# A change to a kernel

A Trainium2 kernel in raw Bass. Each change is traced through the code before it is run; then its result is given, and at the end why.

## The inputs

From the reference program:

~~~python
kernel_name = 'mk_flamingo_gated_d2_seqx_r4_7be636'
~~~

The reference program's inputs, by name, type and shape:

~~~text
x: float32 [16, 112, 256]
ctx_1024: float32 [16, 375, 256]
mask_BxS2_ik0: int32 [16, 375]
g_xattn: float32 [2]
g_ffn: float32 [2]
L0_xattn_ln_t_g: float32 [256]
L0_xattn_ln_t_b: float32 [256]
L0_xattn_ln_a_g: float32 [256]
L0_xattn_ln_a_b: float32 [256]
L0_xattn_Wq: float32 [256, 256]
L0_xattn_bq: float32 [256]
L0_xattn_Wk: float32 [256, 256]
L0_xattn_bk: float32 [256]
L0_xattn_Wv: float32 [256, 256]
L0_xattn_bv: float32 [256]
L0_xattn_ln_p_g: float32 [256]
L0_xattn_ln_p_b: float32 [256]
L0_ffn_router_DE: float32 [256, 8]
L0_ffn_w1_eDF: float32 [8, 256, 704]
L0_ffn_w3_eDF: float32 [8, 256, 704]
L0_ffn_w2_eFD: float32 [8, 704, 256]
L0_ffn_ws1_DF: float32 [256, 704]
L0_ffn_ws3_DF: float32 [256, 704]
L0_ffn_ws2_FD: float32 [704, 256]
L1_xattn_w1_w: float32 [256, 256]
L1_xattn_w1_b: float32 [256]
L1_xattn_w2_w: float32 [256, 512]
L1_xattn_w2_b: float32 [256]
L1_ffn_Wr: float32 [256, 8]
L1_ffn_rb: float32 [8]
L1_ffn_W1: float32 [8, 256, 512]
L1_ffn_W2: float32 [8, 512, 256]
L1_ffn_W3: float32 [8, 256, 512]
L1_ffn_Ws1: float32 [256, 512]
L1_ffn_Ws2: float32 [512, 256]
L1_ffn_Ws3: float32 [256, 512]
~~~

## The kernel

This version passes the check below. Parts that the changes do not touch are left out, as marked.

~~~python
from contextlib import ExitStack
import concourse.bass as bass
from concourse import mybir
F32 = mybir.dt.float32
I32 = mybir.dt.int32
ACT = mybir.ActivationFunctionType
ALU = mybir.AluOpType
AX_X = mybir.AxisListType.X
P = 128
NB, T, S, D = 16, 112, 375, 256
KD = D // P
SJ = 3
# ... lines 13 to 19 left out
E = 8
# ... lines 21 to 23 left out
GT = 4
GN = GT * T
FIRST, LAST = -4, NB + 5
VECTORS, SMALL = 6, 11
class Layer:
    def __init__(self, n, F, K):
        self.n, self.F, self.K = n, F, K
        self.FC = -(-F // P)
        self.tiles = NB * T * K // P + E - 1
        self.halves = -(-F // 512)
        self.FH = F // self.halves
        self.early = NB // GT - n
        self.loop_hi = 4 + (self.tiles - 4) // 4 * 4
    def half(self, c):
        return self.rows(c) <= P // 2
    def rows(self, c):
        return min(P, self.F - c * P)
LAYERS = (Layer(0, 704, 1), Layer(1, 512, 2))
# ... lines 42 to 44 left out
    def take(self, *shape):
        n = 1
        for s in shape:
            n *= s
        for part in self.parts:
            t, a, b = part
            if a + n <= b:
                part[1] = a + n
                v = t[:, a:a + n]
                if len(shape) == 2:
                    v = v.rearrange("p (a b) -> p a b", a=shape[0])
                if len(shape) == 3:
                    v = v.rearrange("p (a b c) -> p a b c", a=shape[0], b=shape[1])
                if len(shape) == 4:
                    v = v.rearrange("p (a b c d) -> p a b c d", a=shape[0], b=shape[1], c=shape[2])
                return v
        raise ValueError("arena is full")
class Count:
    def __init__(self, sem, start=0):
        self.sem, self.start = sem, start
    def at(self, value):
        return value + self.start if self.start else value
class Steps:
    def __init__(self, count):
        self.sem, self.n, self.base = count.sem if count else None, 0, 0
    def one(self):
        self.n += 1
        return 1
    def total(self):
# ... lines 74 to 79 stand in the diff
    return not isinstance(value, int) or value > 0
def upto(value, most):
# ... lines 82 to 84 left out
def tile_of(t, b):
    return t[0:T, bass.ds(b, 1), :].rearrange("p a d -> p (a d)")
def flamingo(nc, x, ctx, mask, g_xattn, g_ffn, ln_t_g, ln_t_b, ln_a_g, ln_a_b, Wq, bq, Wk, bk, Wv, bv, ln_p_g,
# ... lines 88 to 93 left out
    with stack:
        def sb(name, cols, dt=F32):
# ... lines 96 to 101 left out
        xn_rows = [nc.dram_tensor(f"xn_rows{l.n}", [NB, T, D], F32, kind="Internal").ap() for l in LAYERS]
        WCOLS = LAYERS[0].F * 4 * E + LAYERS[0].FC * D * E
        W = sb("expert_weights", WCOLS)
        xs_t = sb("x_stream", NB * D)
        xnT_t = sb("xn_turned", KD * NB * T)
        R = sb("work", 7936)
# ... lines 108 to 110 left out
        ps = stack.enter_context(nc.psum_tensor("ps", [P, 8, 512], F32))
        xs = xs_t[:, :].rearrange("p (b d) -> p b d", b=NB)
        xnT = xnT_t[:, :].rearrange("p (k n) -> p k n", k=KD)
        def expert_views(l):
            n13 = E * 4 * l.F
            gu = W[:, 0:n13].rearrange("p (e m k f) -> p e m k f", e=E, m=2, k=KD)
            back = W[:, n13:n13 + E * l.FC * D].rearrange("p (e c d) -> p e c d", e=E, c=l.FC)
# ... lines 118 to 123 left out
        ident = f.take(P)
        ones = f.take(P)
        before = f.take(T)
# ... lines 127 to 148 left out
        def one_layer(kind, name, l):
            return Count(sem(f"{kind}{l.n}_{name}"))
# ... lines 151 to 154 left out
        A, B = [], []
        for l in LAYERS:
# ... lines 157 to 239 left out
            if l.n == 0:
                m.midT_s = Arena((R, 0, 2688)).take(l.FC, GN)
                sar = Arena((R, 3072, 5888))
# ... lines 243 to 254 left out
            sar = Arena(*spare[0]) if l.n == 0 else Arena((R, 0, 7936), (W, used1, used1 + 4096))
            m.ohc = sar.take(NB * l.K, P)
            m.tab = sar.take(NB * l.K, (2 - l.n) * l.tiles)
            m.oht = m.tab[:, :, 0:l.tiles] if l.n == 0 else sar.take(NB * l.K, l.tiles)
            early = m.ohc.rearrange("p n c -> p (n c)")
            (m.sel, m.eq, m.oh0, m.oh1, m.both, m.acc, m.acc2, m.tot, m.rank) = (
                early[:, j * NB * E:(j + 1) * NB * E].rearrange("p (b e) -> p b e", e=E) for j in range(9))
            m.mx = sar.take(NB)
            m.lk, m.lw = sar.take(2, NB), sar.take(2, NB)
            m.rev = sar.take(E)
            m.thr = sar.take(14)
            m.cmp = sar.take(E, 14)
# ... lines 267 to 272 stand in the diff
            m.pad_i = sar.take(l.tiles).bitcast(I32)
            m.colf = sar.take(P)
            m.tcmp = sar.take(l.tiles, E)
            m.dest = sar.take(NB * l.K)
            m.rev_i, m.thr_i, m.tile_i, m.dest_i = (sar.take(n).bitcast(I32) for n in (E, 14, l.tiles, NB * l.K))
# ... lines 278 to 294 left out
            m.iota_done = one_layer("f", "iota_done", l)
            m.up_copied = one_layer("f", "up_copied", l)
            m.disp_sel = one_layer("f", "disp_sel", l)
            m.ranks_read = one_layer("f", "ranks_read", l)
# ... lines 299 to 301 left out
            m.gate_ready = one_layer("f", "gate_ready", l)
            m.own_dve = one_layer("f", "own_dve", l)
# ... lines 304 to 309 stand in the diff
                m.midT_d = one_layer("f", "midT_d", l)
            else:
# ... lines 312 to 317 left out
            m.gate_done = both_layers("f_gate_done", l, NB // GT * l0.FC)
# ... lines 319 to 352 left out
        def load_expert(eng, l, e4, s):
# ... lines 354 to 356 left out
            back = W[:, E * 4 * l.F:E * (4 * l.F + l.FC * D)]
            for m_, w in ((0, g_w), (1, u_w)):
                src = w.rearrange("e d f -> (e d) f")[bass.ds(e4 * (D // 4), D), :].rearrange("(k p) f -> p k f", p=P)
                eng.dma_start(gu[:, bass.ds(e4 + 2 * m_, 2)], src).then_inc(s.sem, 16)
            full = l.F // P
            rows = b_w.rearrange("e f d -> (e f) d")
# ... lines 363 to 369 left out
        DMAS = [3 + (l.F % P > 0) for l in LAYERS]
        def attention_left(eng, l):
            a = A[l.n]
            eng.wait_ge(a.final_read.sem, a.final_read.at(NB))
            eng.wait_ge(a.logits_ready.sem, a.logits_ready.at(NB))
            eng.wait_ge(a.xnT_ready.sem, a.xnT_ready.at(NB))
# ... lines 376 to 386 left out
        def load_shared(eng, l):
# ... lines 388 to 391 left out
            for k_, w in ((0, g_w), (1, u_w)):
                rows = w.rearrange("(k p) f -> p k f", p=P)
# ... lines 394 to 407 left out
        def _(sp):
# ... lines 409 to 411 left out
            def ctx_load(l, b):
# ... lines 413 to 423 left out
                rows = ctx[b].rearrange("(p j) d -> p (j d)", j=SJ)
# ... lines 425 to 501 left out
            def back(j, u):
                if due(j - 3):
                    sp.wait_ge(m.fin_ready.sem, m.fin_ready.at(j - 3))
                src = yg[1][0:2 * NB * T, :].rearrange("(k n) d -> n k d", k=2)[bass.ds(j * T, T)]
                sp.dma_start(m.fin[0:T, u], src).then_inc(fin_in[u].sem, 16)
# ... lines 507 to 519 left out
        def _(act):
# ... lines 521 to 552 left out
            def attention(l):
                a = A[l.n]
                def body(i, u):
# ... lines 556 to 624 left out
                    if has(b):
                        act.wait_ge(a.router_done.sem, a.router_done.at(b + 1))
                        nc.scalar.activation(tile_of(logits, b), ps[0:T, 3, 264:264 + E], ACT.Copy,
                                             scale=1.0 if l.n == 0 else SCALE).then_inc(a.logits_ready.sem, 1)
# ... lines 629 to 641 left out
            def first_chunk(l, c):
                m = B[l.n]
                r = l.rows(c)
                act.wait_ge(m.gate_done.sem, m.gate_done.at(c + 1))
                if c > 1:
                    act.wait_ge(m.mid_ready.sem, m.mid_ready.at(c - 1))
                nc.scalar.activation(m.silu_s[c % 2][0:r], ps[0:r, 0, 0:GN], ACT.Silu).then_inc(m.silu_ready.sem, 1)
                if l.half(c):
                    up = ps[r:2 * r, 0, 0:GN]
                else:
                    act.wait_ge(m.up_done.sem, m.up_done.at(c + 1))
                    up = ps[0:r, 1, 0:GN]
                nc.scalar.copy(m.midT_s[0:r, c], up).then_inc(m.up_copied.sem, 1)
            def gates(l):
                m = B[l.n]
                act.wait_ge(m.lk_ready.sem, m.lk_ready.at(1))
                nc.scalar.activation(token_w[0:T].rearrange("p b k -> p k b")[:, 0:l.K], m.lw[0:T, 0:l.K], ACT.Sigmoid
                                     ).then_inc(m.gate_ready.sem, 1)
            def shared(l, late=False):
                a, m = A[l.n], B[l.n]
                def group(g):
                    for c in range(l.FC):
                        n = g * l.FC + c
                        r = l.rows(c)
                        act.wait_ge(m.gate_done.sem, m.gate_done.at(n + 1))
                        if due(n - 1):
                            act.wait_ge(m.mid_ready.sem, m.mid_ready.at(n - 1))
                        nc.scalar.activation(m.silu_s[c % 2][0:r], ps[0:r, c % 2, 0:GN], ACT.Silu
                                             ).then_inc(m.silu_ready.sem, 1)
                        if g == 1 or late:
                            if l.half(c):
                                up = ps[r:2 * r, c % 2, 0:GN]
                            else:
# ... lines 675 to 687 stand in the diff
                m = B[l.n]
                C1 = 4
# ... lines 690 to 698 stand in the diff
                            if h == 0:
                                if due(i * l.halves):
                                    act.wait_ge(m.rmid_ready.sem, m.rmid_ready.at(i * l.halves))
                            if l.n == 0 and h == 0 and isinstance(i, int) and i == 0:
                                act.wait_ge(m.slots_ready.sem, m.slots_ready.at(1))
# ... lines 704 to 710 stand in the diff
                            act.wait_ge(m.rout_done.sem, m.rout_done.at(i))
                        nc.scalar.copy(m.midT[:, 0:C1], ps[:, 5, :].rearrange("p (c t) -> p c t", c=C1)
                                       ).then_inc(m.midT_a.sem, 1)
                turn(0, 0)
                run_tiles(act, l, body, 0)
            setup(LAYERS[0])
            attention(LAYERS[0])
            shared(LAYERS[0])
            routed(LAYERS[0])
            act.wait_ge(B[0].rout_done.sem, B[0].rout_done.at(LAYERS[0].tiles))
# ... lines 721 to 727 left out
        def _(pe):
            mm = nc.tensor.matmul
# ... lines 730 to 787 left out
            def attention(l):
                a = A[l.n]
                def body(i, u):
# ... lines 791 to 804 left out
                    if isinstance(i, int) and due(upto(i - 5, NB)):
                        pe.wait_ge(a.xnT_ready.sem, a.xnT_ready.at(upto(i - 5, NB)))
# ... lines 807 to 832 left out
                    if has(b):
# ... lines 834 to 840 left out
                        for k in range(KD):
                            ins = mm(ps[0:T, 7, 0:D], a.crossT[:, k], w[:, k], start=(k == 0), stop=(k == KD - 1))
                        ins.then_inc(a.final_done.sem, 1)
                    b, v = i - 1, (u - 1) % 4
                    if has(b):
# ... lines 846 to 848 left out
                        for k in range(KD):
                            for j in range(SJ):
# ... lines 851 to 856 stand in the diff
                    if due(upto(i + 2, NB)):
                        pe.wait_ge(a.q_ready.sem, a.q_ready.at(upto(i + 2, NB)))
                    if isinstance(i, int) and due(upto(b, NB)):
                        pe.wait_ge(a.logits_ready.sem, a.logits_ready.at(upto(b, NB)))
                    if has(b):
                        pe.wait_ge(a.xnT_ready.sem, a.xnT_ready.at(b + 1))
                        for k in range(KD):
                            ins = mm(ps[0:T, 3, 264:264 + E], xnT[:, k, b * T:(b + 1) * T], route_w[l.n][:, k], start=(k == 0),
# ... lines 865 to 898 left out
            def first_chunk(l, c):
                a, m = A[l.n], B[l.n]
                r = l.rows(c)
                if c == 0:
                    pe.wait_ge(m.shared_in.sem, m.shared_in.at(32 + 32 * l.half(l.FC - 1)))
                    pe.wait_ge(a.kT_ready.sem, a.kT_ready.at(NB))
                    pe.wait_ge(a.xnT_ready.sem, a.xnT_ready.at(GT))
                else:
                    pe.wait_ge(m.silu_ready.sem, m.silu_ready.at(c))
                    pe.wait_ge(m.up_copied.sem, m.up_copied.at(c))
# ... lines 909 to 911 left out
                for half, done in ((0, m.gate_done), (1, m.up_done)):
# ... lines 913 to 915 left out
                    ins.then_inc(done.sem, 1)
            def both(l, g, c, bank):
                m = B[l.n]
                r = l.rows(c)
                for k in range(KD):
                    ins = mm(ps[0:2 * r, bank, 0:GN], m.ws_mix[:, k], xnT[:, k, g * GN:(g + 1) * GN],
                             start=(k == 0), stop=(k == KD - 1))
                ins.then_inc(m.gate_done.sem, 1)
            def ranks(l):
# ... lines 925 to 1012 stand in the diff
                        u = u % 4
                        pe.wait_ge(g_in[u].sem, g_in[u].at(16 * (i // 4 + 1)
# ... lines 1015 to 1024 stand in the diff
                        pe.wait_ge(m.gT_ready.sem, m.gT_ready.at(i + 1))
                        for half, free, done in ((0, m.rsilu_ready, m.rgate_done), (1, m.rmid_ready, m.rup_done)):
                            for h in range(l.halves):
# ... lines 1028 to 1040 stand in the diff
                            if due(i):
                                pe.wait_ge(m.midT_d.sem, m.midT_d.at(i))
                        if due(i - 1):
                            pe.wait_ge(m.y_ready.sem, m.y_ready.at(i - 1))
                        for c in range(l.FC):
                            r = l.rows(c)
                            w = wback[l.n][0:r, bass.ds(e, 1), c, :].rearrange("p a d -> p (a d)")
                            ins = mm(ps[:, 7, 0:D], m.midT[0:r, c], w, start=(c == 0), stop=(c == l.FC - 1))
                        ins.then_inc(m.rout_done.sem, 1)
                    if has(i, l.tiles):
                        pe.wait_ge(m.rmid_ready.sem, m.rmid_ready.at((i + 1) * l.halves))
                        if due(i):
# ... lines 1053 to 1069 stand in the diff
            v_.memset(mv, 1.0).then_inc(init_dve, 1)
            v_.memset(uvar, 1.0).then_inc(init_dve, 1)
            def masks(a):
# ... lines 1073 to 1076 left out
            def weights_before(a):
# ... lines 1078 to 1080 left out
                v_.tensor_tensor(bq_c, bq_c, ps[:, 4, 0:2], ALU.add).then_inc(bias_own, 1)
                v_.tensor_tensor(bk_c, bk_c, ps[:, 4, 2:4], ALU.add).then_inc(bias_own, 1)
# ... lines 1083 to 1099 left out
            def attention(l):
# ... lines 1101 to 1104 left out
                def body(i, u):
# ... lines 1106 to 1112 left out
                    def newton(n):
# ... lines 1114 to 1121 left out
                        else:
                            v_.scalar_tensor_tensor(rstd[:, w1, :] if n == 5 else guess, newt, ROOT[n // 3][1], guess,
                                                    ALU.add, ALU.mult).then_inc(chain.sem, chain.one())
                    newton(0)
                    b, v = i, u
                    if has(b):
# ... lines 1128 to 1130 left out
                        else:
# ... lines 1132 to 1137 left out
                            v_.tensor_tensor_reduce(a.probs[0:T], ps[0:T, 4, 0:S], a.mask_add[0:T, v % 2],
                                                    1.0, -BIG, ALU.add, ALU.max, smax[0:T]).then_inc(own.sem, own.one())
# ... lines 1140 to 1191 left out
                    if has(b) and l.n == 0:
# ... lines 1193 to 1196 left out
                        v_.scalar_tensor_tensor(tile_of(xs, b), a.cross[0:T, w1], rstd[0:T, w1, 3:4], tile_of(xs, b),
                                                ALU.mult, ALU.add).then_inc(a.x_done.sem, 1)
# ... lines 1199 to 1226 left out
                    if l.n == 0:
                        v_.tensor_scalar(uvar[:, 0:5], mv[:, w, 0:5, 1], EPS, None, ALU.add
                                         ).then_inc(own.sem, own.one())
                        v_.tensor_scalar(uvar[:, 5:6], mv[:, w, 5:6, 1], 1.0 + EPS, EPS * EPS, ALU.mult,
                                         ALU.add).then_inc(own.sem, own.one())
                    else:
                        v_.tensor_scalar(uvar, mv[:, w, :, 1], EPS, None, ALU.add).then_inc(own.sem, own.one())
                    dve.wait_ge(own.sem, own.total())
                    v_.tensor_scalar(guess.bitcast(I32), uvar.bitcast(I32), -0.5, float(0x5f1ffff9), ALU.mult,
                                     ALU.add).then_inc(chain.sem, chain.one())
                def final(b, v):
                    dve.wait_ge(a.final_done.sem, a.final_done.at(b + 1))
                    dve.wait_ge(own.sem, own.total())
                    if l.n == 0:
                        if due(b - 1):
                            dve.wait_ge(a.x_done.sem, a.x_done.at(b - 1))
                        v_.scalar_tensor_tensor(a.cross[0:T, v % 2], ps[0:T, 7, 0:D], rinv[0:T, v:v + 1],
                                                a.vbias[0:T], ALU.mult, ALU.add).then_inc(a.final_read.sem, 1)
                    else:
# ... lines 1246 to 1249 left out
                        v_.scalar_tensor_tensor(tile_of(xs, b), ps[0:T, 7, 0:D], rinv[0:T, v:v + 1],
                                                tile_of(xs, b), ALU.mult, ALU.add).then_inc(a.final_read.sem, 1)
                def tail(i, u):
                    b = i + 2
                    if l.n == 1 and has(b):
                        dve.wait_ge(a.xpart_done.sem, a.xpart_done.at(b + 1))
                        dve.wait_ge(a.xb_ready.sem, a.xb_ready.at(b + 1))
                        v_.scalar_tensor_tensor(tile_of(xs, b), ps[0:T, 7, D:2 * D], tanh_a, tile_of(xs, b), ALU.mult,
                                                ALU.add).then_inc(a.xpart_read.sem, 1)
                loop(body)
            def results(l, g):
# ... lines 1261 to 1274 stand in the diff
                def over_e(v):
# ... lines 1276 to 1282 stand in the diff
                for k in range(l.K):
                    oh = (m.oh0, m.oh1)[k]
                    v_.tensor_reduce(m.mx[0:T], m.sel[0:T], AX_X, ALU.max).then_inc(own.sem, own.one())
# ... lines 1286 to 1291 stand in the diff
                    v_.tensor_reduce(m.mx[0:T], m.eq[0:T], AX_X, ALU.max).then_inc(own.sem, own.one())
                    dve.wait_ge(own.sem, own.total())
                    v_.tensor_tensor(oh[0:T], m.eq[0:T], over_e(m.mx[0:T]), ALU.is_equal).then_inc(own.sem, own.one())
                    dve.wait_ge(own.sem, own.total())
                    if k + 1 < l.K:
                        v_.scalar_tensor_tensor(be(m.sel), be(oh), -BIG, be(m.sel), ALU.mult, ALU.add
# ... lines 1298 to 1300 left out
                    v_.tensor_reduce(m.lk[0:T, k], m.acc[0:T], AX_X, ALU.add).then_inc(own.sem, own.one())
                    dve.wait_ge(own.sem, own.total())
                if l.K == 1:
                    v_.tensor_copy(m.both[0:T], m.oh0[0:T]).then_inc(m.disp_sel.sem, 1)
                    v_.tensor_copy(m.lw[0:T, 0], m.lk[0:T, 0]).then_inc(m.lk_ready.sem, 1)
                else:
                    v_.tensor_tensor(m.both[0:T], m.oh0[0:T], m.oh1[0:T], ALU.add).then_inc(m.disp_sel.sem, 1)
# ... lines 1308 to 1313 left out
                v_.tensor_copy(m.colf[0:T], m.col_i[0:T]).then_inc(own.sem, own.one())
                dve.wait_ge(m.disp_pe.sem, m.disp_pe.at(1))
# ... lines 1316 to 1322 stand in the diff
                dve.wait_ge(own.sem, own.total())
                src, dst = m.acc, m.acc2
                d = 1
                while d < NB:
                    v_.tensor_copy(dst[0:T, 0:d], src[0:T, 0:d]).then_inc(own.sem, own.one())
                    v_.tensor_tensor(dst[0:T, d:NB], src[0:T, d:NB], src[0:T, 0:NB - d], ALU.add
# ... lines 1329 to 1337 left out
                v_.tensor_reduce(m.ntile[0:T], m.cmp[0:T], AX_X, ALU.add).then_inc(own.sem, own.one())
# ... lines 1339 to 1343 left out
                while d < E:
                    v_.tensor_copy(c2[0:T, 0:d], c1[0:T, 0:d]).then_inc(own.sem, own.one())
                    v_.tensor_tensor(c2[0:T, d:E], c1[0:T, d:E], c1[0:T, 0:E - d], ALU.add).then_inc(own.sem, own.one())
# ... lines 1347 to 1355 left out
                v_.tensor_tensor(src[0:T], dst[0:T], m.rank[0:T], ALU.add).then_inc(own.sem, own.one())
                dve.wait_ge(own.sem, own.total())
                v_.tensor_tensor(dst[0:T], src[0:T], over_b(c2[0:T]), ALU.add).then_inc(own.sem, own.one())
# ... lines 1359 to 1370 left out
                v_.tensor_reduce(m.texp[0:T], m.tcmp[0:T], AX_X, ALU.add).then_inc(own.sem, own.one())
# ... lines 1372 to 1379 left out
                v_.tensor_scalar(m.padz[0:T], m.tile_no[0:T], 1.0, float(P), ALU.add, ALU.mult).then_inc(own.sem, own.one())
# ... lines 1381 to 1384 left out
                v_.tensor_reduce(m.tlf[0:T], m.oht[0:T], AX_X, ALU.add).then_inc(own.sem, own.one())
# ... lines 1386 to 1394 left out
                if l.n == 0:
                    dve.wait_ge(m.gate_ready.sem, m.gate_ready.at(1))
                    gates = token_w[0:T, :, 0:1].to_broadcast([T, n, l.tiles])
                    v_.tensor_tensor(m.tab[0:T, :, l.tiles:2 * l.tiles], m.oht[0:T], gates, ALU.mult
                                     ).then_inc(own.sem, own.one())
                    dve.wait_ge(own.sem, own.total())
# ... lines 1401 to 1417 stand in the diff
                if l.n == 1:
                    v_.tensor_scalar(m.second, m.slotf, float(NB * T), -float(NB * T), ALU.is_ge, ALU.mult
                                     ).then_inc(own.sem, own.one())
# ... lines 1421 to 1452 stand in the diff
                    if has(i, l.tiles):
                        u = u % 4
# ... lines 1455 to 1460 left out
                        v_.tensor_copy(m.yo[:, u % 2], ps[:, 7, 0:D]).then_inc(m.y_ready.sem, 1)
                def body(i, u):
                    if has(i, l.tiles):
                        for h in range(l.halves):
                            dve.wait_ge(m.rsilu_ready.sem, m.rsilu_ready.at(i * l.halves + h + 1))
                            dve.wait_ge(m.rup_done.sem, m.rup_done.at(i * l.halves + h + 1))
# ... lines 1467 to 1470 left out
                            if l.n == 0:
                                v_.scalar_tensor_tensor(mid, ps[:, 2 + h, 0:l.FH], m.gslot[:, bass.ds(i, 1)], silu,
# ... lines 1473 to 1478 stand in the diff
                        if due(i):
                            dve.wait_ge(m.rout_done.sem, m.rout_done.at(i))
                        v_.tensor_copy(m.midT[:, 4], ps[:, 6, 0:P])
                        r = l.rows(5)
                        v_.tensor_copy(m.midT[0:r, 5], ps[0:r, 6, P:2 * P]).then_inc(m.midT_d.sem, 1)
                run_tiles(dve, l, body, 0)
            masks(A[0])
            attention(LAYERS[0])
# ... lines 1487 to 1499 left out
            def add(j, u):
# ... lines 1501 to 1503 left out
                v_.scalar_tensor_tensor(xt, m.fin[0:T, u, 0], tw[:, 0:1], xt, ALU.mult, ALU.add
                                   ).then_inc(own.sem, own.one())
                dve.wait_ge(own.sem, own.total())
                v_.scalar_tensor_tensor(xt, m.fin[0:T, u, 1], tw[:, 1:2], xt, ALU.mult, ALU.add
                                        ).then_inc(m.fin_ready.sem, 1)
            n = own.n
            with dve.Fori(0, GT * l.early - 3, 4) as r:
                own.base = r
# ... lines 1512 to 1518 stand in the diff
        @block.gpsimd
        def _(pool):
            g_ = nc.gpsimd
            g_.memset(ident, 0.0).then_inc(ident_ready, 1)
            g_.memset(ones, 1.0).then_inc(ident_ready, 1)
            pool.wait_ge(ident_ready, 2)
            g_.affine_select(out=ident, in_=ident, compare_op=ALU.not_equal, fill=1.0, base=0, pattern=[[-1, P]],
# ... lines 1526 to 1555 left out
            def middle(l, g, c, copied):
                m = B[l.n]
                r = l.rows(c)
                pool.wait_ge(m.silu_ready.sem, m.silu_ready.at(g * l.FC + c + 1))
                pool.wait_ge(m.up_copied.sem, m.up_copied.at(copied + c + 1))
                g_.tensor_tensor(m.midT_s[0:r, c], m.silu_s[c % 2][0:r], m.midT_s[0:r, c], ALU.mult
                                 ).then_inc(m.mid_ready.sem, 1)
            def dispatch(l):
                a, m = A[l.n], B[l.n]
                attention_left(pool, l)
                g_.iota(m.rev_i, pattern=[[-1, E]], base=E, channel_multiplier=0).then_inc(m.iota_done.sem, 1)
                g_.iota(m.thr_i, pattern=[[P, 14]], base=0, channel_multiplier=0).then_inc(m.iota_done.sem, 1)
                g_.iota(m.tile_i, pattern=[[1, l.tiles]], base=0, channel_multiplier=0).then_inc(m.iota_done.sem, 1)
                g_.iota(m.dest_i, pattern=[[T, NB], [NB * T, l.K]], base=1, channel_multiplier=1
                        ).then_inc(m.iota_done.sem, 1)
                g_.iota(m.pad_i, pattern=[[P, l.tiles]], base=NB * T * l.K + 1, channel_multiplier=1
                        ).then_inc(m.iota_done.sem, 1)
                g_.iota(m.col_i, pattern=[[1, P]], base=0, channel_multiplier=0).then_inc(m.iota_done.sem, 1)
# ... lines 1574 to 1576 left out
            def routed(l):
# ... lines 1578 to 1580 left out
                rows = xn_rows[l.n].rearrange("b t d -> (b t) d")
# ... lines 1582 to 1638 left out
~~~

## The check

Each version is built for the chip and then run in the instruction-level simulator with its race detector on. The run must end, and the outputs must be finite and agree with the reference within bounds. A version can fail by a data race, a semaphore race, a deadlock, NaN or inf, wrong values, a read of memory that it has not written, or a refusal by the build. The simulator fills memory that was never written with NaN and refuses most reads of bytes that still belong to an earlier tile.

## Change 1, to the kernel above

~~~diff
--- before.py
+++ after.py
@@ -74,6 +74,11 @@
         return self.n if isinstance(self.base, int) else self.base + self.n
 def kv_slot(l, b):
     return b % 4 if l.n == 0 else (4, 6, 7, 5, 0, 1, 2, 3)[b % KV1]
+def read_order(l):
+    return (1, 2, 0, 3) if l.n == 0 else (1, 0, 2, 3)
+def table_bank(part):
+    c = (part + 1) // 2
+    return (c + 1) % 2 + (0 if part % 2 else 2)
 def ups(l, g, c):
     return g * (l.FC - l.half(l.FC - 1)) + c + 1
 def due(value):
@@ -267,6 +272,7 @@
             m.ntile, m.cum, m.cum2 = sar.take(E), sar.take(E), sar.take(E)
             m.posf = sar.take(NB * l.K)
             m.tlf, m.pmf = sar.take(NB * l.K), sar.take(NB * l.K)
+            m.found = sar.take((2 - l.n) * l.tiles)
             m.slotf, m.second = sar.take(l.tiles), sar.take(l.tiles)
             m.tile_no, m.texp = sar.take(l.tiles), sar.take(l.tiles)
             m.padf, m.padz = sar.take(l.tiles), sar.take(l.tiles)
@@ -304,6 +310,7 @@
             m.tab_ready = one_layer("f", "tab_ready", l)
             m.tab_done = one_layer("f", "tab_done", l)
             m.tab_read = one_layer("f", "tab_read", l)
+            m.dest_done = one_layer("f", "dest_done", l)
             m.slots_ready = one_layer("f", "slots_ready", l)
             if l.n == 0:
                 m.late_in = one_layer("f", "late_in", l)
@@ -675,13 +682,14 @@
                                 act.wait_ge(m.up_done.sem, m.up_done.at(ups(l, g, c)))
                                 up = ps[0:r, 2 + c % 2, 0:GN]
                             nc.scalar.copy(m.midT_s[0:r, c], up).then_inc(m.up_copied.sem, 1)
+                        if g == 1 and c == 0:
+                            gates(l)
                 if late:
                     act.wait_ge(m.shared_done.sem, m.shared_done.at(l.early))
                     group(NB // GT - 1)
                     return
                 act.wait_ge(a.cross_done.sem, a.cross_done.at(NB))
                 act.wait_ge(a.final_done.sem, a.final_done.at(NB))
-                gates(l)
                 for g in range(1, l.early):
                     group(g)
             def routed(l):
@@ -690,9 +698,11 @@
                 def turn(i, u):
                     if has(i, l.tiles):
                         act.wait_ge(m.gturn_done.sem, m.gturn_done.at(i + 1))
-                        nc.scalar.copy(m.gT[:, u % 2], ps[:, 4, 0:KD * P].rearrange("p (k t) -> p k t", k=KD)
+                        nc.scalar.copy(m.gT[:, u % 2], ps[:, 2 if i < 2 else 4, 0:KD * P].rearrange("p (k t) -> p k t", k=KD)
                                        ).then_inc(m.gT_ready.sem, 1)
                 def body(i, u):
+                    if i == 0:
+                        turn(1, 1)
                     if has(i, l.tiles):
                         for h in range(l.halves):
                             act.wait_ge(m.rgate_done.sem, m.rgate_done.at(i * l.halves + h + 1))
@@ -704,7 +714,8 @@
                             scale = m.gslot[:, bass.ds(i, 1)] if l.n == 0 else 1.0
                             nc.scalar.activation(m.silu[:, h * l.FH:(h + 1) * l.FH], ps[:, h, 0:l.FH], ACT.Silu, scale=scale
                                                  ).then_inc(m.rsilu_ready.sem, 1)
-                    turn(i + 1, u + 1)
+                    if i > 0:
+                        turn(i + 1, u + 1)
                     if has(i, l.tiles):
                         act.wait_ge(m.mturn_done.sem, m.mturn_done.at(i + 1))
                         if due(i):
@@ -851,6 +862,8 @@
                                 ins = mm(ps[:, 6, k * T:(k + 1) * T], a.kv[0:SR, kv_slot(l, b), j, k * P:(k + 1) * P],
                                          a.pT[0:SR, j], start=(j == 0), stop=(j == SJ - 1))
                         ins.then_inc(a.cross_done.sem, 1)
+                    if i >= NB + 3:
+                        back(l, 0, i - NB - 3)
                     if 0 <= i - DRAIN < l.FC:
                         first_chunk(l, i - DRAIN)
                     b = i - 5
@@ -925,88 +938,101 @@
                 m = B[l.n]
                 pe.wait_ge(m.disp_sel.sem, m.disp_sel.at(1))
                 sel = m.both[0:T].rearrange("p b e -> p (b e)")
-                mm(ps[0:T, 2, 0:NB * E], before[0:T], sel, start=True, stop=True)
+                mm(ps[0:T, 1, 0:NB * E], before[0:T], sel, start=True, stop=True)
                 mm(ps[0:T, 3, 0:NB * E], ones[0:T, 0:T], sel, start=True, stop=True).then_inc(m.disp_pe.sem, 1)
-            def table(l):
+            def table(l, part):
                 m = B[l.n]
-                pe.wait_ge(m.tab_ready.sem, m.tab_ready.at(1))
-                n, cols = NB * l.K, (2 - l.n) * l.tiles
-                for j in range(n):
-                    ins = mm(ps[:, 2, 0:cols], m.ohc[0:T, j], m.tab[0:T, j], start=(j == 0), stop=(j == n - 1))
+                cols, n = (2 - l.n) * l.tiles, 2 * l.FC + (part + 1) // 2
+                if part == 0:
+                    pe.wait_ge(m.tab_ready.sem, m.tab_ready.at(1))
+                if part % 2:
+                    pe.wait_ge(m.silu_ready.sem, m.silu_ready.at(n))
+                else:
+                    pe.wait_ge(m.mid_ready.sem, m.mid_ready.at(n))
+                first = part * NB // 2
+                for j in range(first, first + NB // 2):
+                    ins = mm(ps[:, table_bank(part), 0:cols], m.ohc[0:T, j], m.tab[0:T, j], start=(j == first),
+                             stop=(j == first + NB // 2 - 1))
                 ins.then_inc(m.tab_done.sem, 1)
-            def shared(l, late=False):
+            def back(l, g, c):
                 a, m = A[l.n], B[l.n]
-                if late:
-                    pe.wait_ge(m.rsilu_ready.sem, m.rsilu_ready.at(l.tiles * l.halves))
-                    pe.wait_ge(m.rmid_ready.sem, m.rmid_ready.at(l.tiles * l.halves))
-                    pe.wait_ge(m.gT_ready.sem, m.gT_ready.at(l.tiles))
-                    pe.wait_ge(m.midT_a.sem, m.midT_a.at(l.tiles))
-                    pe.wait_ge(m.y_ready.sem, m.y_ready.at(l.tiles))
-                else:
-                    pe.wait_ge(a.logits_ready.sem, a.logits_ready.at(NB))
+                if c == 0 and g == 0:
                     pe.wait_ge(a.crossT_ready.sem, a.crossT_ready.at(NB))
                     pe.wait_ge(a.final_read.sem, a.final_read.at(NB))
                     pe.wait_ge(m.back_in.sem, m.back_in.at(16 * (DMAS[l.n] - 2)))
-                    pe.wait_ge(a.xnT_ready.sem, a.xnT_ready.at(NB))
-                def back(g, c):
-                    pe.wait_ge(m.mid_ready.sem, m.mid_ready.at(g * l.FC + c + 1))
-                    if c == 0 and g:
-                        pe.wait_ge(m.shared_read.sem, m.shared_read.at(g * GT))
-                    r = l.rows(c)
-                    for j in range(GT):
-                        ins = mm(ps[0:T, 4 + j, 0:D], m.midT_s[0:r, c, j * T:(j + 1) * T], m.ws_back[0:r, c],
-                                 start=(c == 0), stop=(c == l.FC - 1))
-                    if c == l.FC - 1:
-                        ins.then_inc(m.shared_done.sem, 1)
-                def group(g):
+                if c == 0 and g:
+                    pe.wait_ge(m.shared_read.sem, m.shared_read.at(GT * g))
+                pe.wait_ge(m.mid_ready.sem, m.mid_ready.at(g * l.FC + c + 1))
+                r = l.rows(c)
+                for j in range(GT):
+                    ins = mm(ps[0:T, 4 + j, 0:D], m.midT_s[0:r, c, j * T:(j + 1) * T], m.ws_back[0:r, c],
+                             start=(c == 0), stop=(c == l.FC - 1))
+                if c == l.FC - 1:
+                    ins.then_inc(m.shared_done.sem, 1)
+            def chunk(l, g, c):
+                m = B[l.n]
+                n = g * l.FC + c
+                r = l.rows(c)
+                if l.half(c):
+                    pe.wait_ge(m.silu_ready.sem, m.silu_ready.at(n - 1))
+                    pe.wait_ge(m.mid_ready.sem, m.mid_ready.at(n - 1))
+                    both(l, g, c, c % 2)
+                    return
+                for half, bank, free, done in ((0, c % 2, m.silu_ready, m.gate_done),
+                                               (1, 2 + c % 2, m.mid_ready, m.up_done)):
+                    pe.wait_ge(free.sem, free.at(n - 1))
+                    if c == 1 and l.half(l.FC - 1):
+                        pe.wait_ge(m.mid_ready.sem, m.mid_ready.at(n - 1))
+                    if g == 1 and c == 0:
+                        pe.wait_ge(m.silu_ready.sem, m.silu_ready.at(n))
+                        pe.wait_ge(m.up_copied.sem, m.up_copied.at(n))
+                    if g == 1 and c == 1:
+                        pe.wait_ge(m.ranks_read.sem, m.ranks_read.at(2))
+                    part = 2 * c - 3 if half == 0 else 2 * c - 2
+                    if g == 2 and 0 <= part < 2 * l.K:
+                        pe.wait_ge(m.tab_read.sem, m.tab_read.at(part + 1))
+                    pe.nop(nofuse=True)
+                    for k in range(KD):
+                        ins = mm(ps[0:r, bank, 0:GN], m.ws_gu[:, half, k, c * P:c * P + r],
+                                 xnT[:, k, bass.ds(g * GN, GN)], start=(k == 0), stop=(k == KD - 1))
+                    ins.then_inc(done.sem, 1)
+            def shared(l):
+                a, m = A[l.n], B[l.n]
+                for c in range(2, l.FC - 1):
+                    back(l, 0, c)
+                pe.wait_ge(a.logits_ready.sem, a.logits_ready.at(NB))
+                pe.wait_ge(a.xnT_ready.sem, a.xnT_ready.at(NB))
+                last = (0, l.FC - 1)
+                for g in range(1, l.early):
                     for c in range(l.FC):
-                        n = g * l.FC + c
-                        r = l.rows(c)
-                        if l.half(c):
-                            pe.wait_ge(m.silu_ready.sem, m.silu_ready.at(n - 1))
-                            pe.wait_ge(m.mid_ready.sem, m.mid_ready.at(n - 1))
-                            both(l, g, c, c % 2)
-                            back(g, c - 1)
-                            continue
-                        for half, up_bank, free, done in ((0, c % 2, m.silu_ready, m.gate_done),
-                                                          (1, 2 + c % 2, m.mid_ready, m.up_done)):
-                            if due(n - 1):
-                                pe.wait_ge(free.sem, free.at(n - 1))
-                            if c == 1 and l.half(l.FC - 1):
-                                pe.wait_ge(m.mid_ready.sem, m.mid_ready.at(n - 1))
-                            if g == 2 and c == 0 and half == 1:
-                                pe.wait_ge(m.tab_read.sem, m.tab_read.at(1))
-                            if g == 1 and c == 0:
-                                pe.wait_ge(m.silu_ready.sem, m.silu_ready.at(n))
-                                pe.wait_ge(m.up_copied.sem, m.up_copied.at(n))
-                                if half:
-                                    pe.wait_ge(m.ranks_read.sem, m.ranks_read.at(2))
-                            pe.nop(nofuse=True)
-                            for k in range(KD):
-                                ins = mm(ps[0:r, up_bank, 0:GN], m.ws_gu[:, half, k, c * P:c * P + r],
-                                         xnT[:, k, bass.ds(g * GN, GN)], start=(k == 0), stop=(k == KD - 1))
-                            ins.then_inc(done.sem, 1)
-                        if c:
-                            back(g, c - 1)
-                    back(g, l.FC - 1)
-                if not late:
-                    for c in range(l.FC):
-                        back(0, c)
-                        if c == 2:
+                        chunk(l, g, c)
+                        if (g, c) == (1, 0):
                             ranks(l)
-                    for g in range(1, l.early):
-                        group(g)
-                        if g == 1:
-                            table(l)
-                else:
-                    group(NB // GT - 1)
+                        if (g, c) == (l.early - 1, l.FC - 1):
+                            return
+                        if g == 2 and 0 <= 2 * c - 1 < 2 * l.K:
+                            table(l, 2 * c - 1)
+                        back(l, *last)
+                        if g == 2 and 2 * c < 2 * l.K:
+                            table(l, 2 * c)
+                        last = (g, c)
+            def shared_late(l):
+                a, m = A[l.n], B[l.n]
+                pe.wait_ge(m.rsilu_ready.sem, m.rsilu_ready.at(l.tiles * l.halves))
+                pe.wait_ge(m.rmid_ready.sem, m.rmid_ready.at(l.tiles * l.halves))
+                pe.wait_ge(m.gT_ready.sem, m.gT_ready.at(l.tiles))
+                pe.wait_ge(m.midT_a.sem, m.midT_a.at(l.tiles))
+                pe.wait_ge(m.y_ready.sem, m.y_ready.at(l.tiles))
+                g = NB // GT - 1
+                for c in range(l.FC):
+                    chunk(l, g, c)
+                    if c:
+                        back(l, g, c - 1)
+                back(l, g, l.FC - 1)
             def routed(l):
                 m = B[l.n]
                 g_in = (m.g_in0, m.g_in1, m.g_in2, m.g_in3)
-                pe.wait_ge(m.weights_in.sem, m.weights_in.at(16 * DMAS[l.n] * (E - 1 + l.n)))
-                if l.n == 0:
-                    pe.wait_ge(m.late_in.sem, m.late_in.at(16 * DMAS[0]))
-                pe.wait_ge(m.shared_read.sem, m.shared_read.at(GT * l.early))
+                g = l.early - 1
                 C1 = 4
                 def turn(i, u):
                     if has(i, l.tiles):
@@ -1015,10 +1041,13 @@
                                                       if isinstance(i, int) else 4 * (i - u) + 16))
                         if due(i):
                             pe.wait_ge(m.gT_ready.sem, m.gT_ready.at(i))
+                        bank = 2 if i < 2 else 4
                         for k in range(KD):
-                            ins = nc.tensor.transpose(ps[:, 4, k * P:(k + 1) * P], m.g[u][:, k * P:(k + 1) * P], ident)
+                            ins = nc.tensor.transpose(ps[:, bank, k * P:(k + 1) * P], m.g[u][:, k * P:(k + 1) * P], ident)
                         ins.then_inc(m.gturn_done.sem, 1)
                 def body(i, u):
+                    if i == 1:
+                        pe.wait_ge(m.shared_read.sem, m.shared_read.at(GT * g + 1 + read_order(l).index(0)))
                     turn(i + 1, u + 1)
                     if has(i, l.tiles):
                         e = pe.value_load(tile_expert[0:1, bass.ds(i, 1)], min_val=0, max_val=E - 1)
@@ -1028,13 +1057,23 @@
                                 if h == 0:
                                     if due(i * l.halves):
                                         pe.wait_ge(free.sem, free.at(i * l.halves))
+                                    else:
+                                        last_free = (m.silu_ready, m.mid_ready)[half]
+                                        pe.wait_ge(last_free.sem, last_free.at(l.early * l.FC))
+                                        pe.wait_ge(m.gT_ready.sem, m.gT_ready.at(1 + half))
+                                if i == 0 and h == 1:
+                                    pe.wait_ge(m.mid_ready.sem, m.mid_ready.at(l.early * l.FC))
                                 for k in range(KD):
                                     w = wgu[l.n][:, bass.ds(e, 1), half, k, h * l.FH:(h + 1) * l.FH]
                                     ins = mm(ps[:, 2 * half + h, 0:l.FH], m.gT[:, u % 2, k],
                                              w.rearrange("p a f -> p (a f)"), start=(k == 0), stop=(k == KD - 1))
                                 ins.then_inc(done.sem, 1)
+                    if i == 0:
+                        back(l, g, l.FC - 1)
                     if has(i - 1, l.tiles):
                         e = pe.value_load(tile_expert[0:1, bass.ds(i - 1, 1)], min_val=0, max_val=E - 1)
+                        if i == 1:
+                            pe.wait_ge(m.shared_read.sem, m.shared_read.at(GT * l.early))
                         if due(i):
                             pe.wait_ge(m.midT_a.sem, m.midT_a.at(i))
                         if l.FC > C1:
@@ -1053,17 +1092,25 @@
                             pe.wait_ge(m.midT_a.sem, m.midT_a.at(i))
                         for c in range(l.FC):
                             r = l.rows(c)
+                            if i == 0 and c % C1 == 0:
+                                j = read_order(l).index(1 + c // C1)
+                                pe.wait_ge(m.shared_read.sem, m.shared_read.at(GT * g + 1 + j))
                             ins = nc.tensor.transpose(ps[0:r, 5 + c // C1, (c % C1) * P:(c % C1 + 1) * P],
                                                       m.mid[:, c * P:c * P + r], ident)
                         ins.then_inc(m.mturn_done.sem, 1)
+                pe.wait_ge(m.mid_ready.sem, m.mid_ready.at(l.early * l.FC - 1))
                 turn(0, 0)
+                back(l, g, l.FC - 2)
+                pe.wait_ge(m.weights_in.sem, m.weights_in.at(16 * DMAS[l.n] * (E - 1 + l.n)))
+                if l.n == 0:
+                    pe.wait_ge(m.late_in.sem, m.late_in.at(16 * DMAS[0]))
                 run_tiles(pe, l, body, 0)
             for l in LAYERS:
                 setup(l)
                 attention(l)
                 shared(l)
                 routed(l)
-            shared(LAYERS[1], late=True)
+            shared_late(LAYERS[1])
         @block.vector
         def _(dve):
             v_ = nc.vector
@@ -1261,14 +1308,13 @@
                 m = B[l.n]
                 tanh_f = tanh_g[0:T, 2 + l.n:3 + l.n]
                 dve.wait_ge(m.shared_done.sem, m.shared_done.at(g + 1))
-                for j in range(GT):
+                for j in (read_order(l) if g == l.early - 1 else range(GT)):
                     xt = tile_of(xs, g * GT + j)
                     v_.scalar_tensor_tensor(xt, ps[0:T, 4 + j, 0:D], tanh_f, xt, ALU.mult, ALU.add
                                             ).then_inc(m.shared_read.sem, 1)
             def dispatch(l):
                 a, m = A[l.n], B[l.n]
                 own = Steps(m.own_dve)
-                dve.wait_ge(m.iota_done.sem, m.iota_done.at(6))
                 attention_left(dve, l)
                 def be(v):
                     return v[0:T].rearrange("p b e -> p (b e)")
@@ -1276,7 +1322,6 @@
                     return v.unsqueeze(2).to_broadcast([T, NB, E])
                 def over_b(v):
                     return v.unsqueeze(1).to_broadcast([T, NB, E])
-                v_.tensor_copy(m.rev[0:T], m.rev_i[0:T]).then_inc(own.sem, own.one())
                 (v_.tensor_tensor(m.sel[0:T], logits[0:T], over_b(rb_bc[0:T]), ALU.add) if l.n else
                 v_.tensor_copy(m.sel[0:T], logits[0:T])).then_inc(own.sem, own.one())
                 dve.wait_ge(own.sem, own.total())
@@ -1286,6 +1331,9 @@
                     dve.wait_ge(own.sem, own.total())
                     v_.tensor_tensor(m.eq[0:T], m.sel[0:T], over_e(m.mx[0:T]), ALU.is_equal
                                        ).then_inc(own.sem, own.one())
+                    if k == 0:
+                        dve.wait_ge(m.iota_done.sem, m.iota_done.at(6))
+                        v_.tensor_copy(m.rev[0:T], m.rev_i[0:T]).then_inc(own.sem, own.one())
                     dve.wait_ge(own.sem, own.total())
                     v_.tensor_tensor(m.eq[0:T], m.eq[0:T], over_b(m.rev[0:T]), ALU.mult).then_inc(own.sem, own.one())
                     dve.wait_ge(own.sem, own.total())
@@ -1316,7 +1364,7 @@
                 tot = m.tot[0:T]
                 v_.tensor_copy(tot, ps[0:T, 3, 0:NB * E].rearrange("p (b e) -> p b e", b=NB)
                                ).then_inc(m.ranks_read.sem, 1)
-                v_.tensor_copy(m.rank[0:T], ps[0:T, 2, 0:NB * E].rearrange("p (b e) -> p b e", b=NB)
+                v_.tensor_copy(m.rank[0:T], ps[0:T, 1, 0:NB * E].rearrange("p (b e) -> p b e", b=NB)
                                ).then_inc(m.ranks_read.sem, 1)
                 dve.wait_ge(m.ranks_read.sem, m.ranks_read.at(2))
                 v_.tensor_copy(m.acc[0:T], tot).then_inc(own.sem, own.one())
@@ -1401,17 +1449,28 @@
                 v_.tensor_tensor(m.tab[0:T, :, 0:l.tiles], m.oht[0:T], per_slot(m.dest[0:T], l.tiles), ALU.mult
                                  ).then_inc(m.tab_ready.sem, 1)
                 m.dve_steps = own.n
+            def found_part(l, part):
+                m = B[l.n]
+                found = ps[:, table_bank(part), 0:(2 - l.n) * l.tiles]
+                dve.wait_ge(m.tab_done.sem, m.tab_done.at(part + 1))
+                if part == 0:
+                    v_.tensor_copy(m.found, found).then_inc(m.tab_read.sem, 1)
+                else:
+                    dve.wait_ge(m.tab_read.sem, m.tab_read.at(part))
+                    dve.nop(nofuse=True)
+                    v_.tensor_tensor(m.found, m.found, found, ALU.add).then_inc(m.tab_read.sem, 1)
             def slots(l):
                 m = B[l.n]
                 own = Steps(m.own_dve)
                 own.n = m.dve_steps
-                dve.wait_ge(m.tab_done.sem, m.tab_done.at(1))
-                found = ps[:, 2, 0:l.tiles]
+                dve.wait_ge(m.tab_read.sem, m.tab_read.at(2 * l.K))
+                dve.nop(nofuse=True)
+                found = m.found[:, 0:l.tiles]
                 v_.scalar_tensor_tensor(m.padz, found, 0.0, m.padf, ALU.is_equal, ALU.mult).then_inc(own.sem, own.one())
                 if l.n == 0:
                     v_.tensor_scalar(slot_token[:, 0:l.tiles], found, -1.0, 0.0, ALU.add, ALU.max
                                      ).then_inc(own.sem, own.one())
-                    v_.tensor_copy(m.gslot, ps[:, 2, l.tiles:2 * l.tiles]).then_inc(own.sem, own.one())
+                    v_.tensor_copy(m.gslot, m.found[:, l.tiles:2 * l.tiles]).then_inc(own.sem, own.one())
                 else:
                     v_.tensor_scalar(m.slotf, found, -1.0, 0.0, ALU.add, ALU.max).then_inc(own.sem, own.one())
                 dve.wait_ge(own.sem, own.total())
@@ -1421,32 +1480,33 @@
                     dve.wait_ge(own.sem, own.total())
                     v_.tensor_tensor(slot_token[:, 0:l.tiles], m.slotf, m.second, ALU.add).then_inc(own.sem, own.one())
                 v_.scalar_tensor_tensor(slot_dest[:, 0:l.tiles], found, -1.0, m.padz, ALU.add, ALU.add
-                                        ).then_inc(m.tab_read.sem, 1)
-                dve.wait_ge(own.sem, own.total())
-                dve.wait_ge(m.tab_read.sem, m.tab_read.at(1))
+                                        ).then_inc(m.dest_done.sem, 1)
+                dve.wait_ge(own.sem, own.total())
+                dve.wait_ge(m.dest_done.sem, m.dest_done.at(1))
                 dve.nop(nofuse=True).then_inc(m.slots_ready.sem, 1)
-            def shared(l, late=False):
+            def shared(l):
                 m = B[l.n]
-                def middles(g):
+                def middle(g, c):
+                    n = g * l.FC + c
+                    r = l.rows(c)
+                    dve.wait_ge(m.silu_ready.sem, m.silu_ready.at(n + 1))
+                    if (g, c) == (2, 0):
+                        dve.wait_ge(m.shared_done.sem, m.shared_done.at(2))
+                    if not l.half(c):
+                        dve.wait_ge(m.up_done.sem, m.up_done.at(ups(l, g, c)))
+                    up = ps[r:2 * r, c % 2, 0:GN] if l.half(c) else ps[0:r, 2 + c % 2, 0:GN]
+                    v_.tensor_tensor(m.midT_s[0:r, c], m.silu_s[c % 2][0:r], up, ALU.mult
+                                     ).then_inc(m.mid_ready.sem, 1)
+                for g in range(2, l.early):
                     for c in range(l.FC):
-                        n = g * l.FC + c
-                        r = l.rows(c)
-                        dve.wait_ge(m.silu_ready.sem, m.silu_ready.at(n + 1))
-                        if not l.half(c):
-                            dve.wait_ge(m.up_done.sem, m.up_done.at(ups(l, g, c)))
+                        middle(g, c)
                         if c == 0:
-                            dve.wait_ge(m.shared_done.sem, m.shared_done.at(g))
-                        up = ps[r:2 * r, c % 2, 0:GN] if l.half(c) else ps[0:r, 2 + c % 2, 0:GN]
-                        v_.tensor_tensor(m.midT_s[0:r, c], m.silu_s[c % 2][0:r], up, ALU.mult
-                                         ).then_inc(m.mid_ready.sem, 1)
-                if late:
-                    results(l, NB // GT - 1)
-                    return
-                slots(l)
-                results(l, 1)
-                for g in range(2, l.early):
-                    middles(g)
-                    results(l, g)
+                            results(l, g - 1)
+                        for part in (2 * c - 1, 2 * c):
+                            if g == 2 and 0 <= part < 2 * l.K:
+                                found_part(l, part)
+                                if part == 2 * l.K - 1:
+                                    slots(l)
             def routed(l):
                 m = B[l.n]
                 def out(i, u):
@@ -1473,6 +1533,8 @@
                                                         ALU.mult, ALU.mult).then_inc(m.rmid_ready.sem, 1)
                             else:
                                 v_.tensor_tensor(mid, silu, ps[:, 2 + h, 0:l.FH], ALU.mult).then_inc(m.rmid_ready.sem, 1)
+                    if i == 0:
+                        results(l, l.early - 1)
                     out(i - 1, u - 1)
                     if has(i, l.tiles) and l.FC > 4:
                         dve.wait_ge(m.mturn_done.sem, m.mturn_done.at(i + 1))
@@ -1512,7 +1574,7 @@
                 for u in range(4):
                     add(r + u, u)
             own.base, own.n = 0, n + GT * l.early
-            shared(l, late=True)
+            results(l, NB // GT - 1)
             dve.wait_ge(m.shared_read.sem, m.shared_read.at(NB))
             for j in range(GT * l.early, NB):
                 add(j, j % 4)
~~~

### Trace

**Step 1: hunks in order.**
- Helpers `read_order` and `table_bank` are added.
- `m.found` takes 42 columns in layer 0 and 35 in layer 1. Semaphore `dest_done` is new.
- ACT: `gates(l)` moves behind g=1, c=0. `turn` reads bank 2 for i<2. `turn(1, 1)` opens body 0.
- PE attention: `back(l, 0, i - NB - 3)` runs in the last trips.
- PE: ranks use banks 1 and 3. The table is cut into 2K parts. `back`, `chunk`, `shared`, `shared_late` are split out. The last two `back` calls of a layer's last early group move into `routed`.
- PE routed: new waits on `shared_read`, `silu_ready`, `mid_ready`, `gT_ready`.
- DVE: read order, a later `iota_done` wait, rank from bank 1, `found_part`, slots from `m.found`, `results` moved.

**Step 2: constants.** Layer 0: FC=6, K=1, halves=2, early=4, tiles=21, chunk 5 is a half. Layer 1: FC=4, K=2, halves=1, early=3, tiles=35, no half chunk.

**Step 3: are all backs of group 0 issued once?** With `LAST` = 21 and trips ending at 20, i=19 and 20 give c=0 and 1. `shared` does `range(2, l.FC - 1)`, and `last = (0, l.FC - 1)` follows chunk (1,0). Each c appears once. `back(l,0,0)` needs `mid_ready` 1 and `back(l,0,1)` needs 2. Six first chunks fit only if DRAIN ≤ 15, so chunks 0 and 1 were issued by i=16, and no cycle appears. Banks 4 to 7 are written after `crossT_ready(NB)` and `final_read(NB)`. The `xnT_ready(NB)` and `logits_ready(NB)` waits now come later. Logits lie in bank 3, so they are clear. The bank of the xn transposes is in left-out lines, so this point stays open.

**Step 4: chunk (1,0) and ranks.** Layer 0: n=6, with waits `silu_ready` 6 and `up_copied` 6, so banks 0 and 1 of the first chunks are free. The up half goes to bank 2; attention's users of that bank are left out. Ranks write bank 1 (free by `up_copied` 6) and bank 3 (free by `logits_ready(NB)`). Chunk (1,1) takes banks 1 and 3 after `m.ranks_read.at(2)`. Could `results(l, 0)` deadlock against ranks? The old code also put ranks before the last back of group 0, so shared_done 1 already needed `disp_sel`. That dependence is unchanged.

**Step 5: gates on ACT.** ACT reaches `gates` after chunk (1,0), which needs neither ranks nor the table. `lk_ready` comes from DVE without a later ACT product in the printed lines. DVE then waits `gate_ready` 1 in layer 0. There is no cycle.

**Step 6: midT_s overwrites.** ACT writes column c of group 1 after `up_done` or `gate_done` of chunk (1,c). `back(0,c)` is issued before that chunk; the Trainium skill's TensorE page says MATMULs start and complete in program order, so that read has finished. For g=2 and 3, chunk (g,c) likewise follows `back(g-1,c)`, even c=0: `back(1,0)` follows chunk (1,1) and precedes chunk (2,0). These close.

**Step 7: mid_ready has two writers.** Pool gives counts up to 12 and DVE continues at 13. Can they mix? DVE's middle (2,0) waits `m.shared_done.at(2)`, which needs `back(1,5)`, which waited `mid_ready` 12. They are ordered. Layer 1 does the same at 8.

**Step 8: table parts, layer 0.**
- Part 0: bank 3, j 0 to 7, after `mid_ready` 12. Chunk (2,1) half 1 waits `tab_read` 1.
- Part 1: bank (1+1)%2 = 0, j 8 to 15, after `silu_ready` 13, when chunk (2,0)'s gate has been read. Chunk (2,2) half 0 waits `tab_read` 2.

DVE runs middle (2,0), results 1, found 0, middle (2,1), found 1. PE's `back(2,0)` waits `shared_read` 8, which results 1 gives. Each step has its supplier.

**Step 9: table parts, layer 1.** Banks are 3, 0, 2, 1 with waits mid 8, silu 9, mid 9, silu 10. Their next writers are (2,1) up, (2,2) gate, (2,2) up and (2,3) gate, waiting `tab_read` 1, 2, 3, 4. Four parts of 8 cover 32. `found_part(3)` falls at c=2 and is followed by `slots`. PE returns at (2,3) with backs 2 and 3 left, which `routed` issues.

**Step 10: m.found.** Part 0 writes all 128 partitions. Later parts wait `m.tab_read.at(part)` before add, with one PSUM operand. `slots` waits `tab_read` 2K. `slot_dest` now counts on `dest_done`, which is waited before `slots_ready`. The arena total and any left-out waiter on `tab_done` cannot be formed. A printed waiter left with the old meaning was sought and none is there.

**Step 11: iota.** `rev` is copied after `iota_done` 6 and used after `own.total()`. `sel`, `mx` and the first `eq` need no iota. This closes.

**Step 12: routed start.** Layer 0: `mid_ready` 23 frees bank 2 (chunk (3,4) up; chunk 5 is in bank 1). `turn(0,0)` writes bank 2; `turn(1,1)` waits `gT_ready` 1. Gate h=0 goes to bank 0 after `silu_ready` 24. Gate h=1 goes to bank 1 after `mid_ready` 24. The up halves go to banks 2 and 3 after `mid_ready` 24 and `gT_ready` 2. ACT does `turn(1, 1)` first in body 0, so `gT_ready` 2 arrives without `rgate_done`. Layer 1: `mid_ready` 11 covers (2,2) up, and bank 0 follows `silu_ready` 12.

**Step 13: banks 4 to 7 against results.** Order (1,2,0,3), base 12: bank 5 waits 13, bank 6 waits 14, bank 4 (i=1) waits 15, bank 7 waits 16. Layer 1, order (1,0,2,3), base 8: bank 5 waits 9, bank 4 waits 10, bank 7 waits 12. DVE gives mid before `results`, and PE issues the last `back` before it waits `rmid_ready`. No cycle appears.

**Step 14: aliasing in that overlap.** DVE's first `m.mid` and ACT's `m.silu` are written while the last `back` may still read midT_s column FC-1. In layer 0 midT_s is R 0 to 2688. Where mid, silu and gT lie is left out, so this is a residual risk.

**Step 15: middle and last trips.** The unchanged code tests `isinstance(i, int)`, so a trip variable may be a register value. `2 if i < 2 else 4`, `if i == 0` and `if i > 0` are bare. If a comparison made a true object, the loop would use bank 2 and repeat backs. `run_tiles` is left out. With proper answers, i≥2 uses bank 4 on both ACT and PE, and the last tile 20 has no further turn by `has`. PE attention slices `b * T:(b + 1) * T` and indexes a tuple, so integers are plausible there, which makes `i >= NB + 3` harmless.

**Step 16: late group.** n=12: silu and mid 11 are met, and banks are freed by the five `.at(l.tiles…)` waits. `back(l,3,0)` waits `shared_read` 12. DVE calls `results` for g=3. Counts agree.

**Step 17: forecast.** Every printed bank handover and count closes. The riskiest new access is the bank-2 transposes of tiles 0 and 1, closed by the `mid_ready` and `gT_ready.at(1 + half)` waits. Left over are unseen placements (a possible race) and the bare comparisons. A pass is the likelier result.

Verdict before the run: it passes the check (chance of passing: 69 in 100).

### Result

The version passed the check. It also gave the right result on a Trainium2 chip.

## Why change 1 passed

A near version failed with a semaphore race:

~~~text
SemaphoreRace: DVE (I-11639) increments semaphore 163:f_mid_ready from 12 to 13 and is not ordered after PE (I-2959)'s wait for it >= 12, which can be met by Pool (I-13612) (incremented it to 12) and also by this update: on hardware the wait may pass after either.
~~~

From that version to this one:

~~~diff
--- before.py
+++ after.py
@@ -1491,4 +1491,6 @@
                     r = l.rows(c)
                     dve.wait_ge(m.silu_ready.sem, m.silu_ready.at(n + 1))
+                    if (g, c) == (2, 0):
+                        dve.wait_ge(m.shared_done.sem, m.shared_done.at(2))
                     if not l.half(c):
                         dve.wait_ge(m.up_done.sem, m.up_done.at(ups(l, g, c)))
~~~

The riskiest count is `mid_ready` in layer 0, which changes hands from Pool to DVE at 12. `middle(2, 0)` on DVE makes the 13th increment. Its `silu_ready` 13 and `up_done` waits need only PE's chunk (2,0). That chunk's own waits, like ACT's, use n - 1 = 11. PE issues `back` for (1,5) after chunk (2,0), and it waits `mid_ready` 12.

Without a further wait, DVE could raise the count from 11 to 12 before Pool's product for (1,5) exists. `back` could then read column 5 of `midT_s` too early.

The near version lacks `dve.wait_ge(m.shared_done.sem, m.shared_done.at(2))`. Its message says DVE's update from 12 to 13 is not ordered after PE's wait for 12, which Pool also can meet. That PE wait is likely the one in `back` for (1,5); the message gives no source line.

With the line, DVE waits for the `shared_done` increment on that same `back`, which follows PE's wait. The later waits for 12, in table part 0 and chunk (2,1), come behind it on PE. In layer 1 the same line covers the handover at 8.

The deciding rule, that an increment which a wait did not count, and by which the wait can also be met, must be ordered after that wait or after the increments it counted, is the one the message reports broken. The order of the waits comes from the code. The version also gave the right result on the chip. The near version's behaviour there: not run.

The trace in hindsight. The forecast was right. Step 7 decided it: it asked whether two writers of `mid_ready` could mix, and closed that with `m.shared_done.at(2)` and the `back` that waits 12. Steps 8, 9, 12 and 13 recount correctly: table banks 3, 0 and 3, 0, 2, 1, and `shared_read` 13 to 16 and 9, 10, 12.



Steps 3, 4, 10, 14 and 15 rested partly on left-out lines. The pass shows no fault met from the bank of the xn transposes, the arena room, the placement of `m.mid` and `m.silu`, or the bare `i < 2` and `i == 0` tests. Step 7's Pool counts up to 12 were not fully printed; the near message confirms Pool made the twelfth.

To carry over. When a change moves the consumer of a counted semaphore behind the next group's first chunk, check that the engine taking over the increments first waits for something that consumer signals after its own wait, or is otherwise ordered after the increments that this wait counts.
